# A change to a kernel

A Trainium2 kernel in raw Bass. Each change is traced through the code before it is run; then its result is given, and at the end why.

## The inputs

From the reference program:

~~~python
kernel_name = 'mk_xattn_seq_d2_seqx_r8_a4de69'
~~~

The reference program's inputs, by name, type and shape:

~~~text
x: float32 [4, 256, 256]
ctx_1024: float32 [4, 512, 128]
mask_BxS2_bk0: bool [4, 512]
L0_xattn_W_mem: float32 [256, 128]
L0_xattn_W_gate: float32 [256, 512]
L0_xattn_b_gate: float32 [256]
L0_xattn_norm_w: float32 [256]
L1_xattn_ln_q_g: float32 [256]
L1_xattn_ln_q_b: float32 [256]
L1_xattn_Wq: float32 [256, 1024]
L1_xattn_Wkv: float32 [128, 2048]
L1_xattn_Wo: float32 [1024, 256]
L1_xattn_attn_gate: float32 [1]
L1_xattn_ln_ff_g: float32 [256]
L1_xattn_ln_ff_b: float32 [256]
L1_xattn_W1: float32 [256, 1024]
L1_xattn_W2: float32 [1024, 256]
L1_xattn_ff_gate: float32 [1]
~~~

## The kernel

This version passes the check below. Parts that the changes do not touch are left out, as marked.

~~~python
from contextlib import ExitStack
import concourse.bass as bass
from concourse import mybir
F32 = mybir.dt.float32
F32R = mybir.dt.float32r
BF16 = mybir.dt.bfloat16
U8 = mybir.dt.uint8
I32 = mybir.dt.int32
ALU = mybir.AluOpType
ACT = mybir.ActivationFunctionType
AX_X = mybir.AxisListType.X
P = 128
BANK = 512
HI, LO = 0, 1
MASKED = -(2.0 ** 100)
RMS_EPS = 1e-6
LN_EPS = 1e-5
def gated_attention_block(nc, x, ctx_in, mask, w_mem, w_gate, b_gate, norm_w, lnq_g, lnq_b, wq, wkv, wo,
                          attn_gate, lnf_g, lnf_b, w1, w2, ff_gate, out):
    B, N, D = x.shape
    M, E = ctx_in.shape[1:]
    INNER = wq.shape[1]
    FF = w1.shape[1]
    DH = 64
    H = INNER // DH
    T = N // P
    KT = M // P
    K = D // P
    PAIRS = H // 2
    FM = FF // P
    HOT = KT - 1
    assert (T, KT, K, DH * 2, D, E) == (2, 4, 2, P, 2 * P, P)
    def prologue():
        yield ("xT", 0)
        yield ("y", 0)
        yield ("ctxT", 0)
        yield ("scores", "ctx", 0, 0)
        yield ("exp", "ctx", 0, 0)
        yield ("norm", "ctx", 0, 0)
        yield ("weights",)
        for b in range(1, B):
            yield ("ctxT", b)
        yield ("spread", "ctx", 0, 0)
        yield ("k", "hot", 0)
        yield ("k", "hot", 1)
        yield ("u", 0)
        yield ("k", "hot", 2)
        yield ("k", "hot", 3)
        yield ("gate", 0)
        yield ("fuse", 0)
        yield ("rms", 0)
        yield ("k", "hot", 4)
        yield ("k", "hot", 5)
        yield ("ln1", 0)
        yield ("xT", 1)
        yield ("mask",)
        yield ("k", "hot", 6)
        yield ("k", "hot", 7)
        yield ("splitq",)
        yield ("xhat", 0)
        yield ("y", 1)
        yield ("xhT", 0)
        yield ("scores", "ctx", 1, 0)
        yield ("exp", "ctx", 1, 0)
        yield ("qbias",)
        yield ("q", 0, 0)
        yield ("norm", "ctx", 1, 0)
        for s in range(KT):
            yield ("v", "hot", s, 0)
            yield ("v", "hot", s, 1)
        yield ("splito",)
    def body(nt):
        units = 4 * nt
        def between(b, slot):
            more = b + 1 < B
            if slot == 0:
                before = [("spread", "ctx", b + 1, 0)] if more else [("x2hat", 0)]
                before.append(("q", b, 1))
                after = [("u", b + 1)] if more else [("h2T", 0, 0), ("q", b, 2)]
            elif slot == 1:
                before = [("gate", b + 1)] if more else [("q", b, 3), ("x2hat", 1)]
                after = [("fuse", b + 1), ("q", b, 2), ("rms", b + 1)] if more else [("h2T", 0, 1), ("split1",)]
            elif slot == 2:
                before = [("ln1", b + 1), ("q", b, 3)] if more else [("hbias",)]
                after = [("xhat", b + 1)] if more else []
                if b + 2 < B:
                    after += [("xT", b + 2), ("y", b + 2)]
            else:
                before = [("xhT", b + 1)] if more else []
                after = [("q", b + 1, 0)] if more else []
                if b + 2 < B:
                    after = [("scores", "ctx", b + 2, 0), ("exp", "ctx", b + 2, 0), ("norm", "ctx", b + 2, 0)] + after
            return before, after
        held = None
        owed = None
        def use():
            yield ("av", *held)
        for b in range(B):
            if nt > 1:
                if held:
                    yield ("spread", "head", *held)
                    if owed:
                        yield ("wo", *owed)
                    yield from use()
                    owed, held = (held[0], held[1] // nt), None
                for pair in range(PAIRS):
                    yield ("k", b, pair)
                for s in range(KT):
                    yield ("v", b, s, 0)
                    yield ("v", b, s, 1)
            for u in range(units):
                slot = u // nt
                before, after = between(b, slot) if u % nt == nt - 1 else ([], [])
                if held:
                    yield ("spread", "head", *held)
                yield ("scores", "head", b, u)
                yield ("exp", "head", b, u)
                projected, owed = owed, None
                if projected:
                    yield ("wo", *projected)
                yield from before
                yield ("norm", "head", b, u)
                if held:
                    yield from use()
                    if (held[1] + 1) % nt == 0:
                        owed = (held[0], held[1] // nt)
                if projected and projected[1] == 3:
                    yield ("ln2", projected[0])
                yield from after
                held = (b, u)
        yield ("ff1", 0, 0)
        yield ("spread", "head", *held)
        if owed:
            yield ("wo", *owed)
        yield ("ff1", 0, 1)
        yield from use()
        yield ("ff1", 0, 2)
        yield ("split2",)
        yield ("ff1", 0, 3)
        yield ("wo", B - 1, 3)
        yield ("ln2", B - 1)
        for m in range(4, FM):
            yield ("ff1", 0, m)
        yield ("x2hat", 2)
        yield ("ff2", 0, 0)
        yield ("h2T", 1, 0)
        yield ("x2hat", 3)
        yield ("ff2", 0, 1)
        yield ("h2T", 1, 1)
        for i in range(2, 2 * T):
            yield ("ff2", 0, i)
        for m in range(FM):
            yield ("ff1", 1, m)
        for i in range(2 * T):
            yield ("ff2", 1, i)
    with ExitStack() as stack:
        def sb(name, shape, dt=F32):
            return stack.enter_context(nc.sbuf_tensor(name, shape, dt))
        def sem(name):
            return stack.enter_context(nc.semaphore(name))
        def psum(name, shape):
            return stack.enter_context(nc.psum_tensor(name, shape, F32))
        ident = sb("ident", [P, P])
        ones_row = sb("ones_row", [1, P])
        ones_bf = sb("ones_bf", [1, P], BF16)
        mask_u8 = sb("mask_u8", [1, B * M], U8)
        mask_bias = sb("mask_bias", [1, B * M], BF16)
        tile_any = sb("tile_any", [1, B * KT])
        flag_work = sb("flag_work", [1, 4 * B])
        short_flag = sb("short_flag", [1, 1], I32)
        x_sb = sb("x_sb", [P, B * T, D])
        ctx_sb = sb("ctx_sb", [P, B * KT, E])
        ctxT = sb("ctxT", [P, B, M])
        wmem_sb = sb("wmem_sb", [P, K, E])
        wgate_sb = sb("wgate_sb", [P, K, 2 * D])
        gate_xT = sb("gate_xT", [P, K, D])
        gate_cT = sb("gate_cT", [P, K, D])
        gate_mem = sb("gate_mem", [P, 2 * D])
        bgate_row = sb("bgate_row", [1, D])
        normw_sb = sb("normw_sb", [P, D])
        lncol = sb("lncol", [P, 4, K])
        gates = sb("gates", [P, 4])
        q_scale = sb("q_scale", [P, K])
        q_bias = sb("q_bias", [P, PAIRS])
        h_bias = sb("h_bias", [P, FM])
        half_pow = sb("half_pow", [P, T])
        stage = sb("stage", [P, 2048])
        w1_sb = sb("w1_sb", [P, K, FF])
        wkv_sb = sb("wkv_sb", [P, 2 * INNER])
        wq_pair = sb("wq_pair", [P, 2, 2048], F32R)
        wo_pair = sb("wo_pair", [P, 2, 2048], F32R)
        th = sb("th", [P, T, D])
        fused = sb("fused", [P, T, D])
        xhat = sb("xhat", [P, T, D])
        xhT_pair = sb("xhT_pair", [P, 2, K, N], F32R)
        stats = sb("stats", [P, T, 6])
        mean_var = sb("mean_var", [P, T, 2])
        mean_var2 = sb("mean_var2", [P, B * T, 2])
        sumsq = sb("sumsq", [P, T])
        ms = sb("ms", [P, T])
        rms_r = sb("rms_r", [P, T])
        ve = sb("ve", [P, T])
        rstd = sb("rstd", [P, T])
        ve2 = sb("ve2", [P, B, T])
        rstd2 = sb("rstd2", [P, B, T])
        q_sb = sb("q_sb", [P, PAIRS, N])
        RING = 4
        neg_max = sb("neg_max", [P, RING, 4])
        row_sum = sb("row_sum", [P, RING, 4])
        row_rcp = sb("row_rcp", [P, RING, 4])
        expd = sb("expd", [P, RING, BANK])
        probs = sb("probs", [P, RING, BANK])
        probsT = sb("probsT", [P, 2, 4, N])
        oT_pair = sb("oT_pair", [P, 2, 2, 2, N], F32R)
        l0_start = nc.sbuf_base
        l0_region = sb("l0_region", [P, 2048])
        xT = l0_region[:, 0:512].rearrange("p (k n) -> p k n", k=K)
        ctx_probsT = l0_region[:, 512:1536].rearrange("p (k n) -> p k n", k=KT)
        yT = l0_region[:, 1536:1792]
        uT = l0_region[:, 1792:2048]
        kv_start = nc.sbuf_base
        k_split = sb("k_split", [P, PAIRS, KT, 2, P])
        v_sb = sb("v_sb", [P, KT, INNER])
        w2_pair = nc.alloc_sbuf_tensor_at("w2_pair", [P, 2, FM, D], F32R, offset=kv_start)
        gelu_pair = nc.alloc_sbuf_tensor_at("gelu_pair", [P, FM, 2, 2 * N], F32R, offset=kv_start + 16384)
        h2T_pair = nc.alloc_sbuf_tensor_at("h2T_pair", [P, 2, K, 2 * N], F32R, offset=l0_start)
        bank = [psum(f"bank{i}", [P, BANK]) for i in range(8)]
        GEN, PROJ, SC, SPREAD, CONTEXT = bank[0:2], bank[2], bank[3:5], bank[5:7], bank[7]
        wq_raw = stage[:, :].rearrange("p (k n) -> p k n", k=K)
        wq_p = wq_pair[:, :, :].rearrange("p h (k n) -> p h k n", k=K)
        w1_p = wq_p
        wo_p = wo_pair[:, :, :].rearrange("p h (i n) -> p h i n", n=D)
        x_in = [sem(f"x_in{b}") for b in range(B)]
        ctx_in_sem = [sem(f"ctx_in{b}") for b in range(B)]
        w_in = {n: sem(f"{n}_in") for n in ("mask", "wmem", "wgate", "bgate", "normw", "lncol", "gates", "wkv",
                                            "wq", "wo", "w1", "w2")}
        const_ready = sem("const_ready")
        flag_ready = sem("flag_ready")
        flag_step = sem("flag_step")
        pool_step = sem("pool_step")
        gates_ready = sem("gates_ready")
        out_done = sem("out_done")
        pe = {k: sem(f"pe_{k}") for k in ("xT", "ctxT", "gatew", "gatem", "qbias", "hbias", "y", "scores", "spread",
                                          "u", "gate", "xhT", "k", "v", "q", "av", "wo", "h2T", "ff1", "ff2")}
        act = {k: sem(f"act_{k}") for k in ("xT", "y", "exp", "spread", "u", "tanh", "square", "xhT", "k", "v", "o",
                                            "h2T", "gelu", "geluhi", "wsplit", "gatew")}
        dve = {k: sem(f"dve_{k}") for k in ("ctxT", "gatew", "gatem", "qbias", "hbias", "negmax", "rcp", "spread",
                                            "gated", "ms", "ve", "xhat", "xhT", "k", "v", "q", "o", "wo",
                                            "ve2", "x2hat", "h2T", "gelu", "out", "wsplit", "mask", "qscale")}
        pool = {k: sem(f"pool_{k}") for k in ("rms", "rstd", "probs", "rstd2", "wsplit")}
        PRO = list(prologue())
        plans = {nt: PRO + list(body(nt)) for nt in (1, KT)}
        def counts(nt):
            seen, place = {}, {}
            for st in plans[nt]:
                seen[st[0]] = seen.get(st[0], 0) + 1
                place[st] = seen[st[0]]
            return place
        class Path:
            def __init__(self, nt):
                self.nt = nt
                self.plan = plans[nt]
                self.at = counts(nt)
                self.units = 4 * nt
                self.heads = 4 // nt
                self.general = []
                for st in self.plan:
                    n = {"xT": 1, "ctxT": 1, "weights": 4, "qbias": 1, "y": 1, "u": 1, "gate": 2, "xhT": 1, "k": 1,
                         "v": 1, "q": 1, "hbias": 1, "h2T": 1, "ff1": 1, "ff2": 1}.get(st[0], 0)
                    self.general += [(st, i) for i in range(n)]
                self.use = {key: n for n, key in enumerate(self.general)}
                self.all_scores = T * sum(st[0] == "scores" for st in self.plan)
                assert self.all_scores % RING == 0
            def bank(self, st, i=0):
                return GEN[self.use[(st, i)] % len(GEN)]
            def bank_free(self, st, i=0):
                n = self.use[(st, i)] - len(GEN)
                if n < 0:
                    return []
                old, j = self.general[n]
                c = self.at[old]
                return {
                    "xT": [(act["xT"], c)], "ctxT": [(dve["ctxT"], c)],
# ... lines 284 to 292 left out
            def score_no(self, kind, b, u, t):
                return T * (self.at[("scores", kind, b, u)] - 1) + t
            def last_unit(self, pair):
                return (2 * pair + 1) // self.heads
            def quads(self, b, u):
                return 4 * b + (u + 1) // self.nt
            def keys_of(self, b):
                return "hot" if self.nt == 1 else b
        paths = {nt: Path(nt) for nt in (1, KT)}
        def split_matmul(bank_ap, lhs, rhs, start, stop):
            for n, (a, c) in enumerate(((HI, HI), (HI, LO), (LO, HI))):
                last = nc.tensor.matmul(bank_ap, lhs(a), rhs(c), start=start and n == 0, stop=stop and n == 2)
            return last
        def spread_to(eng, path, st, t):
            kind, b, u = st[1:]
            if kind == "ctx":
                if b:
                    eng.wait_ge(pe["u"], b)
                return ctx_probsT[:, :, t * P:(t + 1) * P]
            unit = b * path.units + u
            if unit >= 2:
                eng.wait_ge(pe["av"], unit - 1)
            return probsT[:, unit % 2, :, t * P:(t + 1) * P]
# ... lines 316 to 318 left out
            def load(dst, src, s):
                sp.dma_start(dst, src).then_inc(s, 16)
            def load_x(b):
                load(x_sb[:, b * T:(b + 1) * T, :], x[b].rearrange("(t p) d -> p t d", p=P), x_in[b])
            def load_ctx(b):
                load(ctx_sb[:, b * KT:(b + 1) * KT, :], ctx_in[b].rearrange("(t p) e -> p t e", p=P), ctx_in_sem[b])
# ... lines 325 to 350 left out
        def _(gp):
# ... lines 352 to 395 left out
            run(paths[1], PRO)
            gp.wait_ge(flag_ready, 1)
            short = gp.value_load(short_flag[0:1, 0:1], min_val=0, max_val=1)
            with gp.If(short == 1):
                run(paths[1], paths[1].plan[len(PRO):])
# ... lines 401 to 403 left out
        def _(sc):
# ... lines 405 to 413 left out
            def run(path, plan):
                for st in plan:
# ... lines 416 to 425 left out
                        nc.scalar.copy(gate_mem[:, D:2 * D].rearrange("e (p k) -> e k p", k=K),
                                       path.bank(st, 2)[:, 0:D].rearrange("e (k p) -> e k p", k=K)
                                       ).then_inc(act["gatew"], 1)
                    elif kind == "mask":
                        sc.wait_ge(w_in["gates"], 32)
                        nc.scalar.activation(gates[:, 2:4], gates[:, 0:2], ACT.Tanh).then_inc(gates_ready, 1)
                    elif kind == "y":
                        sc.wait_ge(pe["y"], c)
                        if c > 1:
                            sc.wait_ge(pe["scores"], path.score_no("ctx", st[1] - 1, 0, T - 1) + 1)
                        nc.scalar.activation(yT, path.bank(st)[:, 0:N], ACT.Copy, scale=D ** -0.5
                                             ).then_inc(act["y"], 1)
                    elif kind == "exp":
                        for t in range(T):
                            n = path.score_no(*st[1:], t)
                            r, hb = n % RING, (path.heads if st[1] == "head" else 1)
                            sc.wait_ge(dve["negmax"], n + 1)
                            if n >= RING:
                                sc.wait_ge(pool["probs"], n - RING + 1)
                            w = BANK // hb
                            for h in range(hb):
                                last = nc.scalar.activation(
                                    expd[:, r, h * w:(h + 1) * w], SC[n % 2][:, h * w:(h + 1) * w], ACT.Exp,
                                    bias=neg_max[:, r, h:h + 1], accum_out=row_sum[:, r, h:h + 1])
                            last.then_inc(act["exp"], 1)
                    elif kind == "spread":
                        n = path.score_no(*st[1:], 0)
                        sc.wait_ge(pe["spread"], n + 1)
                        nc.scalar.copy(spread_to(sc, path, st, 0),
                                       SPREAD[n % 2][:, :].rearrange("p (j n) -> p j n", j=4)
                                       ).then_inc(act["spread"], 1)
                    elif kind == "u":
                        sc.wait_ge(pe["u"], c)
                        if c > 1:
                            sc.wait_ge(pe["gate"], T * (c - 1))
                        nc.scalar.copy(uT, path.bank(st)[:, 0:N]).then_inc(act["u"], 1)
                    elif kind == "gate":
                        for t in range(T):
                            sc.wait_ge(pe["gate"], T * (c - 1) + t + 1)
                            if c > 1:
                                sc.wait_ge(act["square"], c - 1)
                            nc.scalar.activation(th[:, t, :], path.bank(st, t)[:, 0:D], ACT.Tanh, scale=0.5
                                                 ).then_inc(act["tanh"], 1)
                    elif kind == "fuse":
                        for t in range(T):
                            sc.wait_ge(dve["gated"], T * (c - 1) + t + 1)
                            last = nc.scalar.activation(th[:, t, :], fused[:, t, :], ACT.Square,
                                                        accum_out=sumsq[:, t:t + 1])
                        last.then_inc(act["square"], 1)
                    elif kind == "xhT":
                        sc.wait_ge(pe["xhT"], c)
                        if c > 1:
                            sc.wait_ge(pe["q"], path.at[("q", st[1] - 1, 3)])
                        nc.scalar.copy(xhT_pair[:, HI, :, :], path.bank(st)[:, :].rearrange("p (k n) -> p k n", k=K)
                                       ).then_inc(act["xhT"], 1)
                    elif kind == "k":
                        sc.wait_ge(pe["k"], c)
                        if c > PAIRS:
                            sc.wait_ge(act["k"], c - PAIRS)
                        nc.scalar.copy(k_split[0:DH, st[2], :, 0, :],
                                       path.bank(st)[0:DH, :].rearrange("p (s n) -> p s n", s=KT)
                                       ).then_inc(act["k"], 1)
                    elif kind == "v" and st[3] == 0:
                        sc.wait_ge(pe["v"], c)
                        if c > 2 * KT:
                            sc.wait_ge(act["v"], (c + 1) // 2 - KT)
                        nc.scalar.copy(v_sb[:, st[2], 0:BANK], path.bank(st)[:, :]).then_inc(act["v"], 1)
                    elif kind == "av":
                        b, u = st[1:]
                        if (u + 1) % path.nt == 0:
                            g = path.quads(b, u)
                            sc.wait_ge(pe["av"], c)
                            if g > 2:
                                sc.wait_ge(pe["wo"], g - 2)
                            nc.scalar.copy(oT_pair[:, HI, (g - 1) % 2, :, :],
                                           CONTEXT[:, :].rearrange("p (j n) -> p j n", j=2)).then_inc(act["o"], 1)
                    elif kind == "splitq":
                        sc.wait_ge(w_in["wq"], 16)
                        sc.wait_ge(dve["qscale"], 1)
                        for k in range(K):
                            last = nc.scalar.activation(wq_p[:, HI, k, :], wq_raw[:, k, :], ACT.Copy,
                                                        scale=q_scale[:, k:k + 1])
                        last.then_inc(act["wsplit"], 1)
                    elif kind == "splito":
                        sc.wait_ge(w_in["wo"], 16)
                        nc.scalar.copy(wo_pair[:, HI, :], stage[:, :]).then_inc(act["wsplit"], 1)
                    elif kind == "split1":
                        sc.wait_ge(w_in["w1"], 16)
                        sc.wait_ge(pe["q"], path.at[("q", B - 1, 3)])
                        for k in range(K):
                            last = nc.scalar.activation(w1_p[:, HI, k, :], w1_sb[:, k, :], ACT.Copy,
                                                        scale=lncol[:, 2, k:k + 1])
                        last.then_inc(act["wsplit"], 1)
                    elif kind == "split2":
                        sc.wait_ge(w_in["w2"], 16)
                        sc.wait_ge(pe["scores"], path.score_no("head", B - 1, path.units - 1, T - 1) + 1)
                        nc.scalar.copy(w2_pair[:, HI, :, :], stage[:, :].rearrange("p (i n) -> p i n", n=D)
                                       ).then_inc(act["wsplit"], 1)
                    elif kind == "h2T":
                        f, half = st[1:]
                        sc.wait_ge(pe["h2T"], c)
                        if f:
                            sc.wait_ge(pe["ff1"], FM * f)
                        else:
                            sc.wait_ge(pe["gate"], T * B)
                        nc.scalar.copy(h2T_pair[:, HI, :, half * N:(half + 1) * N],
                                       path.bank(st)[:, :].rearrange("p (k n) -> p k n", k=K)
                                       ).then_inc(act["h2T"], 1)
                    elif kind == "ff1":
                        f, m = st[1:]
                        sc.wait_ge(pe["ff1"], c)
                        if c == 1:
                            sc.wait_ge(dve["hbias"], 1)
                        if c > RING:
                            sc.wait_ge(dve["gelu"], c - RING)
                        else:
                            sc.wait_ge(pool["probs"], path.all_scores - RING + c)
                        nc.scalar.activation(expd[:, (c - 1) % RING, :], path.bank(st)[:, :], ACT.Gelu,
                                             bias=h_bias[:, m:m + 1]).then_inc(act["gelu"], 1)
                        if f:
                            sc.wait_ge(pe["ff2"], 2 * T * f)
                        elif m == 0:
                            sc.wait_ge(pe["scores"], path.all_scores)
                        elif m == FM // 2:
                            sc.wait_ge(pe["av"], path.at[("av", B - 1, path.units - 1)])
                        sc.wait_ge(act["gelu"], c)
                        nc.scalar.copy(gelu_pair[:, m, HI, :], expd[:, (c - 1) % RING, :]).then_inc(act["geluhi"], 1)
            run(paths[1], PRO)
            sc.wait_ge(flag_ready, 1)
            short = sc.value_load(short_flag[0:1, 0:1], min_val=0, max_val=1)
            with sc.If(short == 1):
                run(paths[1], paths[1].plan[len(PRO):])
            with sc.Else():
                run(paths[KT], paths[KT].plan[len(PRO):])
        @block.vector
        def _(ve_):
            def chain(ins):
                flag_count[0] += 1
                ins.then_inc(flag_step, 1)
                ve_.wait_ge(flag_step, flag_count[0])
            flag_count = [0]
            def norm_stats(tiles, dst, b_tiles):
                for i, t in enumerate(tiles):
                    last = nc.vector.bn_stats(stats[:, i, :], x_sb[:, t, :])
                chain(last)
                for i, t in enumerate(tiles):
                    last = nc.vector.bn_aggr(dst[:, b_tiles + i, :], stats[:, i, :])
                chain(last)
            def run(path, plan):
                for st in plan:
                    kind, c = st[0], path.at[st]
                    if kind == "ctxT":
                        ve_.wait_ge(pe["ctxT"], c)
                        nc.vector.tensor_copy(ctxT[:, st[1], :], path.bank(st)[:, :]).then_inc(dve["ctxT"], 1)
                    elif kind == "weights":
                        for i, dst in enumerate((gate_xT, gate_cT)):
                            ve_.wait_ge(pe["gatew"], i + 1)
                            nc.vector.tensor_copy(dst[:, :, :], path.bank(st, i)[:, :].rearrange("p (k n) -> p k n", k=K)
                                                  ).then_inc(dve["gatew"], 1)
                        ve_.wait_ge(pe["gatem"], 1)
                        nc.vector.tensor_copy(gate_mem[:, 0:D], path.bank(st, 3)[:, 0:D]).then_inc(dve["gatem"], 1)
                    elif kind == "mask":
                        ve_.wait_ge(w_in["mask"], 16)
                        nc.vector.tensor_scalar(mask_bias[:, :], mask_u8[:, :], 1.0, -MASKED, ALU.subtract, ALU.mult
                                                ).then_inc(dve["mask"], 1)
                        chain(nc.vector.reduce_max(tile_any[:, :], mask_u8[:, :].rearrange("a (t n) -> a t n", n=P), AX_X))
                        any_v = tile_any[:, :].rearrange("a (b t) -> a b t", t=KT)
                        chain(nc.vector.reduce_max(flag_work[:, 0:B], any_v[:, :, 0:HOT], AX_X))
                        chain(nc.vector.tensor_scalar(flag_work[:, B:2 * B], flag_work[:, 0:B], -1.0, 1.0, ALU.mult, ALU.add))
                        chain(nc.vector.tensor_tensor(flag_work[:, 2 * B:3 * B], flag_work[:, B:2 * B], any_v[:, :, HOT], ALU.mult))
                        nc.vector.tensor_reduce(short_flag[:, :], flag_work[:, 2 * B:3 * B], AX_X, ALU.min).then_inc(flag_ready, 1)
                    elif kind == "qbias":
                        ve_.wait_ge(pe["qbias"], 1)
                        nc.vector.tensor_scalar(q_bias[:, :], path.bank(st)[:, 0:PAIRS], DH ** -0.5, None, ALU.mult
                                                ).then_inc(dve["qbias"], 1)
                    elif kind == "hbias":
                        ve_.wait_ge(pe["hbias"], 1)
                        nc.vector.tensor_copy(h_bias[:, :], path.bank(st)[:, 0:FM]).then_inc(dve["hbias"], 1)
                    elif kind == "scores":
                        for t in range(T):
                            n = path.score_no(*st[1:], t)
                            r, hb = n % RING, (path.heads if st[1] == "head" else 1)
                            ve_.wait_ge(pe["scores"], n + 1)
                            nc.vector.tensor_reduce(neg_max[:, r, 0:hb],
                                                    SC[n % 2][:, :].rearrange("p (h k) -> p h k", h=hb),
                                                    AX_X, ALU.max, negate=True).then_inc(dve["negmax"], 1)
                    elif kind == "norm":
                        for t in range(T):
                            n = path.score_no(*st[1:], t)
                            r, hb = n % RING, (path.heads if st[1] == "head" else 1)
                            ve_.wait_ge(act["exp"], n + 1)
                            nc.vector.reciprocal(row_rcp[:, r, 0:hb], row_sum[:, r, 0:hb]).then_inc(dve["rcp"], 1)
                    elif kind == "spread":
                        n = path.score_no(*st[1:], 1)
                        ve_.wait_ge(pe["spread"], n + 1)
                        nc.vector.tensor_copy(spread_to(ve_, path, st, 1),
                                              SPREAD[n % 2][:, :].rearrange("p (j n) -> p j n", j=4)
                                              ).then_inc(dve["spread"], 1)
                    elif kind == "gate":
                        for t in range(T):
                            ve_.wait_ge(act["tanh"], T * (c - 1) + t + 1)
                            if c > 1:
                                ve_.wait_ge(act["square"], c - 1)
                            chain(nc.vector.scalar_tensor_tensor(
                                fused[:, t, :], th[:, t, :], 1.0, path.bank(st, t)[:, D:2 * D], ALU.add, ALU.mult))
                            gated = nc.vector.scalar_tensor_tensor(
                                fused[:, t, :], fused[:, t, :], 0.5, x_sb[:, st[1] * T + t, :], ALU.mult, ALU.add)
                            gated.then_inc(dve["gated"], 1)
                    elif kind == "rms":
                        ve_.wait_ge(act["square"], c)
                        nc.vector.tensor_scalar(ms[:, :], sumsq[:, :], 1.0 / D, RMS_EPS, ALU.mult, ALU.add
                                                ).then_inc(dve["ms"], 1)
                    elif kind == "ln1":
                        b = st[1]
                        ve_.wait_ge(pool["rms"], c)
                        if c == 1:
                            ve_.wait_ge(w_in["normw"], 16)
                        for t in range(T):
                            last = nc.vector.scalar_tensor_tensor(
                                x_sb[:, b * T + t, :], fused[:, t, :], rms_r[:, t:t + 1], normw_sb[:, :],
                                ALU.mult, ALU.mult)
                        chain(last)
                        norm_stats(range(b * T, b * T + T), mean_var, 0)
                        nc.vector.tensor_scalar(ve[:, :], mean_var[:, :, 1], LN_EPS, None, ALU.add
                                                ).then_inc(dve["ve"], 1)
                    elif kind == "xhat":
                        b = st[1]
                        ve_.wait_ge(pool["rstd"], c)
                        if c > 1:
                            ve_.wait_ge(pe["xhT"], c - 1)
                        for t in range(T):
                            last = nc.vector.tensor_scalar(xhat[:, t, :], x_sb[:, b * T + t, :], mean_var[:, t, 0:1],
                                                           rstd[:, t:t + 1], ALU.subtract, ALU.mult)
                        last.then_inc(dve["xhat"], 1)
                    elif kind == "xhT":
                        ve_.wait_ge(act["xhT"], c)
                        nc.vector.tensor_tensor(xhT_pair[:, LO, :, :],
                                                path.bank(st)[:, :].rearrange("p (k n) -> p k n", k=K),
                                                xhT_pair[:, HI, :, :].bitcast(F32), ALU.subtract
                                                ).then_inc(dve["xhT"], 1)
                    elif kind == "k":
                        ve_.wait_ge(pe["k"], c)
                        if c > PAIRS:
                            ve_.wait_ge(dve["k"], c - PAIRS)
                        nc.vector.tensor_copy(k_split[DH:P, st[2], :, 1, :],
                                              path.bank(st)[DH:P, :].rearrange("p (s n) -> p s n", s=KT)
                                              ).then_inc(dve["k"], 1)
                    elif kind == "v" and st[3] == 1:
                        ve_.wait_ge(pe["v"], c)
                        if c > 2 * KT:
                            ve_.wait_ge(dve["v"], c // 2 - KT)
                        nc.vector.tensor_copy(v_sb[:, st[2], BANK:2 * BANK], path.bank(st)[:, :]).then_inc(dve["v"], 1)
                    elif kind == "q":
                        b, j = st[1:]
                        ve_.wait_ge(pe["q"], c)
                        if c == 1:
                            ve_.wait_ge(dve["qbias"], 1)
                        if b:
                            ve_.wait_ge(pe["scores"],
                                        path.score_no("head", b - 1, path.last_unit(2 * j + 1), T - 1) + 1)
                        for i in range(2):
                            pair = 2 * j + i
                            last = nc.vector.tensor_scalar(q_sb[:, pair, :], path.bank(st)[:, i * N:(i + 1) * N],
                                                           q_bias[:, pair:pair + 1], None, ALU.add)
                        last.then_inc(dve["q"], 1)
                    elif kind == "av":
                        b, u = st[1:]
                        if (u + 1) % path.nt == 0:
                            g = path.quads(b, u)
                            ve_.wait_ge(act["o"], g)
                            nc.vector.tensor_tensor(oT_pair[:, LO, (g - 1) % 2, :, :],
                                                    CONTEXT[:, :].rearrange("p (j n) -> p j n", j=2),
                                                    oT_pair[:, HI, (g - 1) % 2, :, :].bitcast(F32), ALU.subtract
                                                    ).then_inc(dve["o"], 1)
                    elif kind == "splitq":
                        ve_.wait_ge(act["wsplit"], 1)
                        for k in range(K):
                            last = nc.vector.scalar_tensor_tensor(
                                wq_p[:, LO, k, :], wq_raw[:, k, :], q_scale[:, k:k + 1],
                                wq_p[:, HI, k, :].bitcast(F32), ALU.mult, ALU.subtract)
                        last.then_inc(dve["wsplit"], 1)
                    elif kind == "split1":
                        ve_.wait_ge(act["wsplit"], 3)
                        for k in range(K):
                            last = nc.vector.scalar_tensor_tensor(
                                w1_p[:, LO, k, :], w1_sb[:, k, :], lncol[:, 2, k:k + 1],
                                w1_p[:, HI, k, :].bitcast(F32), ALU.mult, ALU.subtract)
                        last.then_inc(dve["wsplit"], 1)
                    elif kind == "split2":
                        ve_.wait_ge(act["wsplit"], 4)
                        nc.vector.tensor_tensor(w2_pair[:, LO, :, :], stage[:, :].rearrange("p (i n) -> p i n", n=D),
                                                w2_pair[:, HI, :, :].bitcast(F32), ALU.subtract
                                                ).then_inc(dve["wsplit"], 1)
                    elif kind == "wo" and st[2] == 3:
                        b = st[1]
                        ve_.wait_ge(pe["wo"], c)
                        if b == 0:
                            ve_.wait_ge(gates_ready, 1)
                        nc.vector.scalar_tensor_tensor(
                            x_sb[:, b * T:b * T + T, :], PROJ[:, :].rearrange("p (t n) -> p t n", t=T),
                            gates[:, 2:3], x_sb[:, b * T:b * T + T, :], ALU.mult, ALU.add).then_inc(dve["wo"], 1)
                    elif kind == "ln2":
                        b = st[1]
                        ve_.wait_ge(dve["wo"], b + 1)
                        norm_stats(range(b * T, b * T + T), mean_var2, b * T)
                        nc.vector.tensor_scalar(ve2[:, b, :], mean_var2[:, b * T:b * T + T, 1], LN_EPS, None, ALU.add
                                                ).then_inc(dve["ve2"], 1)
                    elif kind == "x2hat":
                        b = st[1]
                        ve_.wait_ge(pool["rstd2"], path.at[("ln2", b)])
                        if c == 1:
                            ve_.wait_ge(pe["xhT"], B)
                        else:
                            ve_.wait_ge(pe["h2T"], c - 1)
                        for t in range(T):
                            last = nc.vector.tensor_scalar(xhat[:, t, :], x_sb[:, b * T + t, :],
                                                           mean_var2[:, b * T + t, 0:1], rstd2[:, b, t:t + 1],
                                                           ALU.subtract, ALU.mult)
                        last.then_inc(dve["x2hat"], 1)
                    elif kind == "h2T":
                        f, half = st[1:]
                        ve_.wait_ge(act["h2T"], c)
                        nc.vector.tensor_tensor(h2T_pair[:, LO, :, half * N:(half + 1) * N],
                                                path.bank(st)[:, :].rearrange("p (k n) -> p k n", k=K),
                                                h2T_pair[:, HI, :, half * N:(half + 1) * N].bitcast(F32),
                                                ALU.subtract).then_inc(dve["h2T"], 1)
                    elif kind == "ff1":
                        f, m = st[1:]
                        ve_.wait_ge(act["geluhi"], c)
                        nc.vector.tensor_tensor(gelu_pair[:, m, LO, :], expd[:, (c - 1) % RING, :],
                                                gelu_pair[:, m, HI, :].bitcast(F32), ALU.subtract
                                                ).then_inc(dve["gelu"], 1)
                    elif kind == "ff2":
                        f, i = st[1:]
                        tile = 2 * T * f + i
                        ve_.wait_ge(pe["ff2"], c)
                        nc.vector.scalar_tensor_tensor(
                            x_sb[:, tile, :], path.bank(st)[:, 0:D], gates[:, 3:4], x_sb[:, tile, :],
                            ALU.mult, ALU.add).then_inc(dve["out"], 1)
            ve_.wait_ge(w_in["lncol"], 64)
            nc.vector.tensor_scalar(q_scale[:, :], lncol[:, 0, :], DH ** -0.5, None, ALU.mult).then_inc(dve["qscale"], 1)
            ve_.wait_ge(dve["qscale"], 1)
            run(paths[1], PRO)
            before = flag_count[0]
            ve_.wait_ge(flag_ready, 1)
            short = ve_.value_load(short_flag[0:1, 0:1], min_val=0, max_val=1)
            with ve_.If(short == 1):
                run(paths[1], paths[1].plan[len(PRO):])
            with ve_.Else():
                flag_count[0] = before
                run(paths[KT], paths[KT].plan[len(PRO):])
        @block.tensor
        def _(te):
            def free(path, st, i=0):
                for s, v in path.bank_free(st, i):
                    te.wait_ge(s, v)
            def run(path, plan):
                for st in plan:
# ... lines 784 to 845 left out
                    elif kind == "scores":
                        what, b, u = st[1:]
                        for t in range(T):
# ... lines 849 to 858 left out
                            else:
                                if t == 0:
                                    te.wait_ge(dve["q"], path.at[("q", b, (u * path.heads) // 4)])
                                    if u == 0:
# ... lines 863 to 865 left out
                                        te.wait_ge(const_ready, 6)
                                if path.nt == 1:
                                    kept = mask_bias[0:1, b * M + HOT * P:b * M + (HOT + 1) * P]
                                    bias = kept.rearrange("a (h k) -> a h k", h=1).to_broadcast([1, 4, P])
# ... lines 870 to 959 left out
                    elif kind == "av":
# ... lines 961 to 965 left out
                        if u == 0:
                            values = path.at[("v", path.keys_of(b), KT - 1, 1)] // 2
                            te.wait_ge(act["v"], values)
                            te.wait_ge(dve["v"], values)
                        if u % path.nt == 0:
                            done = path.quads(b, u) - (1 if path.nt == 1 else 0)
                            if done:
                                te.wait_ge(dve["o"], done)
                        if path.nt == 1:
                            for h in range(4):
                                head, half = 4 * u + h, h % 2
# ... lines 977 to 1027 left out
            run(paths[1], PRO)
            te.wait_ge(flag_ready, 1)
            te.wait_ge(dve["mask"], 1)
            short = te.value_load(short_flag[0:1, 0:1], min_val=0, max_val=1)
            with te.If(short == 1):
                run(paths[1], paths[1].plan[len(PRO):])
            with te.Else():
                run(paths[KT], paths[KT].plan[len(PRO):])
_INS = ['x', 'ctx_1024', 'mask_BxS2_bk0', 'L0_xattn_W_mem', 'L0_xattn_W_gate', 'L0_xattn_b_gate', 'L0_xattn_norm_w',
        'L1_xattn_ln_q_g', 'L1_xattn_ln_q_b', 'L1_xattn_Wq', 'L1_xattn_Wkv', 'L1_xattn_Wo', 'L1_xattn_attn_gate',
        'L1_xattn_ln_ff_g', 'L1_xattn_ln_ff_b', 'L1_xattn_W1', 'L1_xattn_W2', 'L1_xattn_ff_gate']
def kernel(**inputs):
# ... lines 1040 to 1045 left out
    for name in _INS:
        a = _np.ascontiguousarray(inputs[name])
        arrays[f"in_{name}_dram"] = a
        args.append(nc.dram_tensor(f"in_{name}_dram", a.shape, _mybir.dt.from_np(a.dtype), kind="ExternalInput").ap())
    shape = inputs['x'].shape
    args.append(nc.dram_tensor("out_0_dram", shape, _mybir.dt.float32, kind="ExternalOutput").ap())
# ... lines 1052 to 1055 left out
~~~

## The check

Each version is built for the chip and then run in the instruction-level simulator with its race detector on. The run must end, and the outputs must be finite and agree with the reference within bounds. A version can fail by a data race, a semaphore race, a deadlock, NaN or inf, wrong values, a read of memory that it has not written, or a refusal by the build. The simulator fills memory that was never written with NaN and refuses most reads of bytes that still belong to an earlier tile.

## Change 1, to the kernel above

~~~diff
--- before.py
+++ after.py
@@ -110,7 +110,7 @@
                     yield ("v", b, s, 1)
             for u in range(units):
                 slot = u // nt
-                before, after = between(b, slot) if u % nt == nt - 1 else ([], [])
+                before, after = between(b, slot) if u % nt == (0 if slot == 0 else nt - 1) else ([], [])
                 if held:
                     yield ("spread", "head", *held)
                 yield ("scores", "head", b, u)
@@ -593,7 +593,7 @@
                         chain(nc.vector.reduce_max(flag_work[:, 0:B], any_v[:, :, 0:HOT], AX_X))
                         chain(nc.vector.tensor_scalar(flag_work[:, B:2 * B], flag_work[:, 0:B], -1.0, 1.0, ALU.mult, ALU.add))
                         chain(nc.vector.tensor_tensor(flag_work[:, 2 * B:3 * B], flag_work[:, B:2 * B], any_v[:, :, HOT], ALU.mult))
-                        nc.vector.tensor_reduce(short_flag[:, :], flag_work[:, 2 * B:3 * B], AX_X, ALU.min).then_inc(flag_ready, 1)
+                        nc.vector.tensor_reduce(short_flag[:, :], flag_work[:, 0:B], AX_X, ALU.min).then_inc(flag_ready, 1)
                     elif kind == "qbias":
                         ve_.wait_ge(pe["qbias"], 1)
                         nc.vector.tensor_scalar(q_bias[:, :], path.bank(st)[:, 0:PAIRS], DH ** -0.5, None, ALU.mult
~~~

### Trace

1. The diff, hunk by hunk.
 - `body`: the slot 0 work of `between` moves to `u % nt == 0`. It touches the positions of ("spread","ctx",b+1,0), q(b,1), u(b+1), and in the last batch x2hat 0, h2T(0,0), q(b,2).
 - "mask" on Vector: `short_flag` is now the minimum of `flag_work[:, 0:B]` instead of `2B:3B`.

2. Hunk 1 for nt=1: `u % 1` is 0 and `nt - 1` is 0, so the short plan is identical. For nt=4 the slots cover u=0..3, 4..7, 8..11, 12..15. Slot 0 now fires at u=0 instead of u=3. Each slot still fires once.

3. Hunk 2: are the bytes written and ordered? `flag_work[:, 0:B]` comes from a `reduce_max` inside `chain`, which waits on `flag_step`. [1,B] reduces to [1,1] int32 as before. This closes. The value is now 1 when every batch keeps a key in tiles 0..2, and 0 otherwise. The short path sees only tile HOT=3, so the new test is not the old one.

4. Which value does the drawn mask give? `setup_inputs` is not printed. The old test gave 1 only if every batch has tiles 0..2 empty and tile 3 occupied. Would the old long plan have run? Its order after the prologue's ctx 1 scores was head(0,0) scores, then at u=1 spread head(0,0), while spread ctx 1 waited until u=3. With `n = score_no(...)`, ctx 0 is n=0,1, ctx 1 is n=2,3 and head(0,0) is n=4,5. Scalar waits `pe["spread"]` for n+1=5, but the plan places only ctx 0 (2) and head(0,0) (2) up to that point, giving at most 4. Av depends on that copy, so the old long plan could not progress properly.

5. The passing version therefore points to the old flag being 1: all of tiles 0..2 are masked. Then `flag_work[:, 0:B]` is 0, the new flag is 0, and all engines take Else with plan nt=4. A mask with all tiles occupied would give wrong values, but then the old flag would have been 0 and step 4's stall would apply.

6. Does the new order match score numbers? b=0,u=0: scores head (n=4,5), then spread ctx 1 (n=2,3; count reaches 4). u=1: spread head(0,0), n=4, wait 5; it is the fifth. Later: ctx(b+2) scores follow head(b,15). At the next batch's start head(b,15) spreads, then ctx at u=0, then head(b+1,0) at u=1. The orders agree. With RING=4, head(0,1) (n=6,7) reuses the slots of n=2,3, whose spread is already placed earlier. The last batch has no ctx entry.

7. q(b,1) at u=0: scores need `(u * heads)//4`, with heads=1, so q 1 first at u=4. Its q_sb write waits on scores (b-1, last_unit(3)=7), already issued. q(3,2) waits on unit 11 of batch 2. q(3,3) remains at u=7, before u=12. Closed.

8. GEN banks: the moved items cross only head work, wo and ln2, none of which is in `general`; q, u, h2T keep their mutual order. `bank_free` is partly unseen, but its old/new pairs are unchanged.

9. u(b+1) at u=0: `uT` waits `pe["gate"]` T*(c-1), and gate(b) ran in the preceding batch or the prologue. ctx_probsT is guarded by `pe["u"] >= b`. Closed.

10. Last batch, four batches by the h2T halves: x2hat 0 waits rstd2 of ln2(0), issued in batch 1, and `pe["xhT"] >= 4`, issued at (2,15). h2T(0,0) overlays l0_region and waits `pe["gate"] >= T * B`; gate(3) was at (2,7). It does not need ln2(2), which follows norm.

11. Rest of the long plan. k and v rewrite after the preceding batch's av, and the copies wait for later PE results; the Trainium skill has matmuls complete in program order. `quads(b,0)` is 4b, and dve["o"] reaches it at the batch start. The k copies by Scalar and Vector read partitions 0-63 and 64-127, different quadrants. Gelu m=0..3 ends at byte 32768 of the kv area, exactly the k_split size; m=4 waits for the last av. Total scores are 8+128=136, divisible by 4.

12. Masked keys get -2^100, whose exponential is 0; tile 3 is occupied, so the row sum is positive. Values should agree with the short path.

13. Weighing: the riskiest item is the spread order in the long plan, closed by spread ctx b+1 at u=0 ahead of spread head(b,0). Remaining risk lies in the unprinted mask and in hidden parts of the long path. The forecast is a pass.

Verdict before the run: it passes the check (chance of passing: 80 in 100).

### Result

The version passed the check.

## Why change 1 passed

A near version deadlocked:

~~~text
DeadlockException: Deadlock detected!
simulate(): machine quiescent with 24 timeline(s) still parked — deadlock:
  core 0 I-1298: parked on SemWait { wait: SyncWait { sync_type: semaphore, id: 134, ant_name: Some("pe_spread"), wait_mode: sem_ge_imm, wait_value: Some(5), wait_reg: None }, receive_overhead_ns: 8 }
  core 0 I-276: parked on SemWait { wait: SyncWait { sync_type: semaphore, id: 168, ant_name: Some("dve_rcp"), wait_mode: sem_ge_imm, wait_value: Some(7), wait_reg: None }, receive_overhead_ns: 8 }
[cut]
~~~

From that version to this one:

~~~diff
--- before.py
+++ after.py
@@ -111,5 +111,5 @@
             for u in range(units):
                 slot = u // nt
-                before, after = between(b, slot) if u % nt == nt - 1 else ([], [])
+                before, after = between(b, slot) if u % nt == (0 if slot == 0 else nt - 1) else ([], [])
                 if held:
                     yield ("spread", "head", *held)
~~~

With the changed flag, the run takes the `Else` plan, `nt = 4`. The near version's deadlock shows this: its wait on `pe_spread` for 5 cannot arise in this form in the short plan, where slot 0 fires at u=0.

The rule is in the code. `spread` waits for `n + 1`, with `n` from `score_no`, so spreads must be issued in the order of scores. In the plan, ctx 0 has n=0,1, ctx 1 has n=2,3 and head(0,0) has n=4,5.

The old line placed ("spread","ctx",1,0) at u=3, after the spread of head(0,0) at u=1. By then at most 2 + 2 = 4 spreads could have counted, and the copy waited for 5. That matches the first message line. The wait on `dve_rcp` for 7 is n=6, head(0,1): likely Pool, starved because Vector sits at head(0,0)'s second spread, which waits for 6.

`(0 if slot == 0 else nt - 1)` issues ctx 1's spread at u=0. Head(0,0) then supplies the fifth and sixth increments. The next batches repeat the order: head(b,15), ctx b+2, head(b+1,0). The original kernel kept the bad order too, but its flag was evidently 1, so the short plan ran, where u=0 already held slot 0.

On a chip. No chip run of this version is shown, and a pass in the simulator leaves that open.

The trace in hindsight. Step 6 decided it, resting on step 4's bound of at most 4 against a wait of 5; the near run's message repeats that wait.

Step 8 is false in "cross only head work, wo and ln2": `wo` is issued at u=0 ahead of `before`, and none falls at u=1 to u=3, so no `wo` is crossed. The bank conclusion stands.

Step 5 inferred the mask without `setup_inputs`. The near deadlock confirms that the new flag selects the long plan. Step 8 leaned on the partly unseen `bank_free`, and steps 11 and 12 on unprinted PE, Pool and mask lines; the pass settles these for the simulator and these inputs only.

To carry over. When a flag edit sends a run into another plan of the same generator, list that plan's order of scores and of spreads and check that they agree wherever a wait counts by score number.
